# A change to a kernel

A Trainium2 kernel in raw Bass. Each change is traced through the code before it is run; then its result is given, and at the end why.

## The inputs

From the reference program:

~~~python
kernel_name = 'mk_xattn_ffn_d1_seqx_r2_a94c8f'
~~~

The reference program's inputs, by name, type and shape:

~~~text
x: float32 [4, 2048, 512]
ctx_768: float32 [4, 77, 384]
L0_xattn_Wq: float32 [512, 512]
L0_xattn_bq: float32 [512]
L0_xattn_Wk: float32 [384, 512]
L0_xattn_bk: float32 [512]
L0_xattn_Wv: float32 [384, 512]
L0_xattn_bv: float32 [512]
L0_xattn_W1: float32 [512, 1024]
L0_xattn_b1: float32 [1024]
L0_xattn_W2: float32 [1024, 512]
L0_xattn_b2: float32 [512]
L0_ffn_Wg: float32 [8, 512]
L0_ffn_ln_scale: float32 [8, 512]
L0_ffn_ln_bias: float32 [8, 512]
L0_ffn_W1: float32 [8, 512, 128]
L0_ffn_b1: float32 [8, 128]
L0_ffn_W2: float32 [8, 128, 512]
L0_ffn_b2: float32 [8, 512]
~~~

## The kernel

This version passes the check below. Parts that the changes do not touch are left out, as marked.

~~~python
from contextlib import ExitStack
import concourse.bass as bass
from concourse import mybir
F32 = mybir.dt.float32
F32R = mybir.dt.float32r
BF16 = mybir.dt.bfloat16
U32 = mybir.dt.uint32
I32 = mybir.dt.int32
ALU = mybir.AluOpType
ACT = mybir.ActivationFunctionType
AX = mybir.AxisListType.X
P = 128
D = 512
KD = D // P
TD = 384
KT = TD // P
NB = 4
TOK = 2048
M = 77
HEADS = 16
HD = D // HEADS
HG = P // HD
SCALE = float(HD) ** -0.5
F = 1024
MF = F // P
NE = 8
EH = 128
EPS = 1e-5
N = NB * TOK
BLK = 512
SUB = BLK // P
NBLK = N // BLK
BPB = TOK // BLK
SC = HG * M
CH = [103, 103, 102]
CO = [0, 103, 206]
NC = len(CH)
SLOTS = 8
ROW = 516
# ... lines 40 to 45 stand in the diff
        _a, _z = max(M * _h, CO[_c]), min(M * _h + M, CO[_c] + CH[_c])
        if _a < _z:
            PIECES.append((_c, _a - CO[_c], _a - M * _h, _z - _a, _h))
def xattn_moe_kernel(nc, A, out):
    region = nc.dram_tensor("region", [NE * REG + P, ROW], F32).ap()
# ... lines 51 to 53 left out
    def at(name, shape, dt, offset):
        return nc.alloc_sbuf_tensor_at(name, shape, dt, offset=offset)
    def size(shape, dt):
        n = 2 if dt == BF16 else 4
        for s in shape[1:]:
            n *= s
        return (n + 31) // 32 * 32
    def sb(name, shape, dt=F32):
        o = (end[0] + 31) // 32 * 32
        end[0] = o + size(shape, dt)
        return at(name, shape, dt, o), o
    wq, wq_at = sb("wq", [P, 2, KD, D], F32R)
    w1, w1_at = sb("w1", [P, 2, KD, F], F32R)
    w2, w2_at = sb("w2", [P, 2, MF, D], F32R)
    wg, _ = sb("wg", [P, 2, KD, NE], F32R)
    kbd, kbd_at = sb("kbd", [P, 2, KD, SC], F32R)
    vbd, _ = sb("vbd", [P, 2, KD, NC, P], F32R)
# ... lines 71 to 73 left out
    actA, actA_at = sb("actA", [P, 2, KD, BLK], F32R)
    actQ, _ = sb("actQ", [P, 2, KD, BLK], F32R)
    actH, actH_at = sb("actH", [P, 2, SLOTS, BLK], F32R)
    E, E_at = sb("E", [P, KD, SUB, SC])
    xn = [sb(f"xn{i}", [P, D]) for i in range(2)]
    xn_at = xn[0][1]
    xn = [t[0] for t in xn]
    htmp = [sb(f"htmp{i}", [P, BLK]) for i in range(2)]
    htmp_at = htmp[0][1]
    htmp = [t[0] for t in htmp]
    b2bc, _ = sb("b2bc", [P, D])
# ... lines 85 to 90 stand in the diff
    bq, _ = sb("bq", [P, KD])
    bk, _ = sb("bk", [P, KD])
    b1, _ = sb("b1", [P, MF])
    mx, _ = sb("mx", [P, KD * SUB, HG])
    sm, _ = sb("sm", [P, KD, SUB * HG])
    rc, _ = sb("rc", [P, KD, SUB * HG])
    bn, _ = sb("bn", [P, SUB, 6])
    bn2, _ = sb("bn2", [P, SUB, 6])
    mv, _ = sb("mv", [P, SUB, 2])
    mvx, _ = sb("mvx", [P, SUB, 2])
    nw, _ = sb("nw", [P, 3, SUB])
    rx, _ = sb("rx", [P, SUB])
    r1, _ = sb("r1", [P, SUB])
    r2, _ = sb("r2", [P, SUB])
    nmr, _ = sb("nmr", [P, SUB])
    tB, _ = sb("tB", [P, SUB])
    lg, _ = sb("lg", [P, SUB, NE])
    lw, _ = sb("lw", [P, SUB, NE])
    lm, _ = sb("lm", [P, SUB])
    oh, _ = sb("oh", [P, SUB, NE], BF16)
    cum, _ = sb("cum", [P, NE], BF16)
    rk, _ = sb("rk", [P, SUB, NE])
    posf, _ = sb("posf", [P, SUB])
    pos = [sb(f"pos{i}", [P, SUB], U32)[0] for i in range(2)]
    assert end[0] <= nc.sbuf_usable_end, (end[0], nc.sbuf_usable_end)
    xt = lambda s: E[:, s, :, :].rearrange("p a c -> p (a c)")[:, 0:D]
    lgT = E[0:NE, 0, :, :].rearrange("p a c -> p (a c)")[:, D + 64:D + 64 + BLK]
    wk_raw = at("wk_raw", [P, KT, D], F32, E_at)
    wv_raw = at("wv_raw", [P, KT, D], F32, E_at + 4 * KT * D)
    ctxT = at("ctxT", [P, KT, NB * M], F32, E_at + 8 * KT * D)
    wq_raw = at("wq_raw", [P, KD * D], F32, actH_at)
# ... lines 122 to 129 stand in the diff
    bvbc = at("bvbc", [M, D], F32, w1_at + size([P, 2, KD, NB * M], F32) + 24 * D)
# ... lines 131 to 139 stand in the diff
        return at(name, shape, dt, o[0] - size(shape, dt))
    rowB = [sb2(f"rowB{i}", [P, ROW]) for i in range(NROW)]
    assert o[0] <= w2_at + size([P, 2, MF, D], F32)
# ... lines 143 to 156 stand in the diff
    padu = sb2("padu", [P, NE], U32)
    cnt = sb2("cnt", [P, NE])
    cti = sb2("cti", [P, NE], I32)
    ctl = sb2("ctl", [P, NE])
    cinc = sb2("cinc", [P, NE])
    stp = sb2("stp", [P, NE])
    ex = sb2("ex", [1, NT])
    rw = sb2("rw", [1, NT])
    exi = sb2("exi", [1, NT], I32)
    rwi = sb2("rwi", [1, NT], I32)
    assert o[0] <= rows_at[0] + size([P, SUB, ROW], F32)
    jt = at("jt", [1, NT, NE], F32, xn_at)
    ge = at("ge", [1, NT, NE], F32, htmp_at)
    with ExitStack() as ctx:
        bank = [ctx.enter_context(nc.psum_tensor(f"bank{i}", [P, 512], F32)) for i in range(8)]
# ... lines 172 to 178 stand in the diff
        scat = [sem(f"scat{i}") for i in range(2)]
        st_pad = sem("st_pad")
        ld_row = [sem(f"ld_row{i}") for i in range(NROW)]
        st_out = [sem(f"st_out{i}") for i in range(NROW)]
        dve_chain, act_chain, pool_chain = sem("dve_chain"), sem("act_chain"), sem("pool_chain")
        S = {n: sem(n) for n in (
            "pe_k act_k dve_k pe_v dve_vf act_v dve_v pool_zero dve_const "
            "act_wq dve_wq act_w1 dve_w1 act_w2a dve_w2a act_w2b dve_w2b "
# ... lines 187 to 196 stand in the diff
        def attention_tail(b):
            for c in range(NC):
                step("PT", b, 0, c)
            if b:
                step("X2STAT", b - 1)
            for g in range(KD):
                if g + 1 < KD:
                    for c in range(NC):
# ... lines 205 to 228 left out
        for b in range(NBLK):
            last = b == NBLK - 1
            if (b + 1) % BPB == 0 and not last:
                step("KLOAD", (b + 1) // BPB)
            attention_tail(b)
# ... lines 234 to 240 stand in the diff
                    step("DRAIN")
                step("H", b, m)
                if b and m == 0:
                    for s in range(SUB):
# ... lines 245 to 265 left out
            if not last:
                step("Q", b + 1, 0)
                for g in range(KD):
# ... lines 269 to 271 left out
                        step("Y", b, 2)
                    for s in range(SUB):
                        step("S", b + 1, g, s)
                    step("EXP", b + 1, g)
# ... lines 276 to 282 stand in the diff
            if not last:
                step("SUM", b + 1, KD - 1)
            step("Y", b, 3)
        step("X2STAT", NBLK - 1)
        step("DRAIN")
        step("XTT", NBLK - 1)
        for s in range(SUB):
            step("TT", NBLK - 1, s)
        step("ROWTAIL", NBLK - 1)
        step("B1")
        step("L", NBLK - 1)
        step("LT", NBLK - 1)
        step("RK", NBLK - 1)
# ... lines 296 to 310 stand in the diff
            "XT": lambda b, s: (S["dve_xT"], SUB * b + s + 1),
            "Q": lambda b, m: (S["dve_q"], KD * b + m + 1),
            "S": lambda b, g, s: (S["dve_sub"], SUB * (KD * b + g) + s + 1),
            "PT": lambda b, g, c: (S["dve_pt"], NC * (KD * b + g) + c + 1),
# ... lines 315 to 317 left out
            "TT": lambda b, s: (S["dve_tt"], SUB * b + s + 1),
            "L": lambda b: (S["act_l"], b + 1),
            "LT": lambda b: (S["dve_lg"], b + 1),
            "RK": lambda b: (S["dve_rk"], b + 1),
# ... lines 322 to 328 stand in the diff
        bank_of, before, users = {}, {}, [None] * 8
        n = 0
        for kind, *i in sched:
            if kind in freed:
                for _ in range(2 if kind == "B1" else 1):
                    key = (kind, *i)
                    bank_of.setdefault(key, []).append(n % 8)
                    if users[n % 8] is not None:
                        before.setdefault(key, []).append(users[n % 8])
                    users[n % 8] = freed[kind](*i)
                    n += 1
        def own_bank(eng, *key):
            for s, v in before.get(key, []):
                eng.wait_ge(s, v)
            return bank[bank_of[key][0]]
        def of(*key):
            return bank[bank_of[key][0]]
        def split3(a, b):
            return ((a[0], b[0]), (a[0], b[1]), (a[1], b[0]))
        def f32(ap):
            return ap.bitcast(F32)
        counts = {"dve": 0, "act": 0, "pool": 0}
        def dve_link(eng, ins):
            counts["dve"] += 1
            ins.then_inc(dve_chain, 1)
            eng.wait_ge(dve_chain, counts["dve"])
# ... lines 355 to 364 left out
        def issued(ins):
            counts["dve"] += 1
            ins.then_inc(dve_chain, 1)
            return counts["dve"]
        def grouped(ap, n):
            return ap.rearrange("p (h k) -> p h k", h=n)
        def spread(ap, n):
            return ap.unsqueeze(2).to_broadcast([ap.shape[0], ap.shape[1], n])
        def sp_setup(sp):
            sp.dma_start(ctxT[:], A["ctxT"]).then_inc(L["ctx"], 16)
            sp.dma_start(wk_raw[:], A["Wk"]).then_inc(L["wk"], 16)
            small = [(ident[:], A["ident"]), (c_raw[:], A["masks"]), (prio[:], A["prio"]), (base[:], A["base"]),
                     (ids[:], A["ids"]), (bq[:], A["bq"]), (bk[:], A["bk"]), (b1[:], A["b1"]),
                     (wg_raw[:], A["WgT"]), (b2bc[:], A["b2"].to_broadcast([P, D])), (bvbc[:], A["bv"].to_broadcast([M, D]))]
            for dst, src in small:
                sp.dma_start(dst, src).then_inc(L["consts"], 16)
            return len(small)
        NSMALL = 11
        def sp_setup2(sp):
            sp.dma_start(wq_raw[:], A["Wq"]).then_inc(L["wq"], 16)
            sp.dma_start(wv_raw[:], A["Wv"]).then_inc(L["wv"], 16)
            sp.dma_start(w1_raw[:], A["W1"]).then_inc(L["w1"], 16)
            sp.dma_start(w2_raw[0][:], A["W2"][:, 0:MF * D // 2]).then_inc(L["w2a"], 16)
            sp.dma_start(w2_raw[1][:], A["W2"][:, MF * D // 2:]).then_inc(L["w2b"], 16)
        def sp_xload(sp, b):
# ... lines 390 to 394 left out
            src = A["x"][b * BLK:(b + 1) * BLK, :].rearrange("(s p) d -> p s d", p=P)
# ... lines 396 to 405 left out
        def sp_kload(sp, i):
# ... lines 407 to 409 left out
            else:
                sp.wait_ge(S["pe_s"], KD * SUB * BPB * i)
# ... lines 412 to 416 left out
        def sp_vload(sp, i):
# ... lines 418 to 421 left out
            else:
                sp.wait_ge(S["pe_av"], KD * BPB * i)
            for c, r, k, m, h in PIECES:
                for part in range(2):
                    src = v_parts[i, part, k:k + m, :].rearrange("k (g h f) -> k g h f", g=KD, h=HG)[:, :, h, :]
                    sp.dma_start(f32(vbd[r:r + m, part, :, c, HD * h:HD * h + HD]), src).then_inc(ld_v, 16)
        KLOADS, VLOADS = HG * KD, 2 * len(PIECES)
        def sp_vstore(sp, i):
# ... lines 430 to 443 stand in the diff
            sp.wait_ge(scat[0], 16 * SUB * (NBLK // 2))
# ... lines 445 to 450 stand in the diff
            sp.wait_ge(L["tab"], 48)
            sp.dma_start(region[NE * REG:NE * REG + P, :], padrow[:]).then_inc(L["pad0"], 16)
        def pool_setup(pool):
            z = lambda ap: nc.gpsimd.memset(ap, 0.0)
            z(f32(kbd[:])).then_inc(S["pool_zero"], 1)
            z(f32(vbd[:])).then_inc(S["pool_zero"], 1)
            z(rows[0][:, :, D:ROW]).then_inc(S["pool_zero"], 1)
        def dve_setup(dve):
            dve.memset(cum[:], 0.0)
# ... lines 460 to 465 stand in the diff
        def pe_kp(pe, m):
            p = own_bank(pe, "KP", m)
            if m == 0:
                pe.wait_ge(L["ctx"], 16)
                pe.wait_ge(L["wk"], 16)
            for k in range(KT):
                mm = pe.matmul(p[:, 0:NB * M], wk_raw[:, k, P * m:P * m + P], ctxT[:, k, :],
                               start=k == 0, stop=k == KT - 1)
            mm.then_inc(pe_k, 1)
        def act_kp(act, m):
            if m == 0:
                act.wait_ge(L["consts"], 16 * NSMALL)
            act.wait_ge(pe_k, m + 1)
            act.activation(k_hl[:, 0, m, :], of("KP", m)[:, 0:NB * M], ACT.Identity,
                           bias=bk[:, m:m + 1]).then_inc(S["act_k"], 1)
        def dve_kp(dve, m):
            dve.wait_ge(S["act_k"], m + 1)
            dve.scalar_tensor_tensor(k_hl[:, 1, m, :], of("KP", m)[:, 0:NB * M], bk[:, m:m + 1],
                                     f32(k_hl[:, 0, m, :]), ALU.add, ALU.subtract).then_inc(S["dve_k"], 1)
        def pe_vp(pe, i):
            p = own_bank(pe, "VP", i)
            pe.wait_ge(L["wv"], 16)
            for k in range(KT):
                mm = pe.matmul(p[0:M, :], ctxT[:, k, M * i:M * i + M], wv_raw[:, k, :],
                               start=k == 0, stop=k == KT - 1)
            mm.then_inc(pe_v, 1)
        def dve_vp(dve, i):
# ... lines 493 to 495 left out
            dve.tensor_tensor(v_f[i % 2][:], of("VP", i)[0:M, :], bvbc[:], ALU.add).then_inc(S["dve_vf"], 1)
            dve.wait_ge(S["act_v"], i + 1)
            dve.tensor_tensor(v_hl[i % 2][:, 1], v_f[i % 2][:], f32(v_hl[i % 2][:, 0]),
                              ALU.subtract).then_inc(S["dve_v"], 1)
        def act_vp(act, i):
# ... lines 501 to 503 left out
            act.activation(v_hl[i % 2][:, 0], v_f[i % 2][:], ACT.Identity).then_inc(S["act_v"], 1)
        def act_convert(act, w, raw, ld, done):
            act.wait_ge(ld, 16)
            act.activation(w, raw, ACT.Identity).then_inc(done, 1)
        def dve_convert(dve, lo, hi, raw, hi_done, done):
            dve.wait_ge(hi_done, 1)
            dve.tensor_tensor(lo, raw, f32(hi), ALU.subtract).then_inc(done, 1)
        wq_hl = [wq[:, h].rearrange("p k n -> p (k n)") for h in range(2)]
        w1_hl = [w1[:, h].rearrange("p k n -> p (k n)") for h in range(2)]
        w2_hl = [[w2[:, h, MF // 2 * j:MF // 2 * (j + 1)].rearrange("p k n -> p (k n)") for h in range(2)]
                 for j in range(2)]
        def act_conv_wq(act):
            act_convert(act, wq_hl[0], wq_raw[:], L["wq"], S["act_wq"])
        def dve_conv_wq(dve):
            dve_convert(dve, wq_hl[1], wq_hl[0], wq_raw[:], S["act_wq"], S["dve_wq"])
        def act_conv_w12(act):
# ... lines 520 to 522 left out
            act_convert(act, w1_hl[0], w1_raw[:], L["w1"], S["act_w1"])
            act_convert(act, w2_hl[1][0], w2_raw[1][:], L["w2b"], S["act_w2b"])
            act_convert(act, w2_hl[0][0], w2_raw[0][:], L["w2a"], S["act_w2a"])
# ... lines 526 to 565 left out
        def dve_xn(dve, b, s):
# ... lines 567 to 569 left out
            dve.tensor_scalar(xn[s % 2][:], rows[b % 2][:, s, 0:D], mvx[:, s, 0:1], rx[:, s:s + 1],
                              ALU.subtract, ALU.mult).then_inc(S["dve_xn"], 1)
        def pe_xT(pe, b, s):
            p = own_bank(pe, "XT", b, s)
            if b == 0 and s == 0:
                pe.wait_ge(L["consts"], 16 * NSMALL)
            pe.wait_ge(S["dve_xn"], SUB * b + s + 1)
            for k in range(KD):
                mm = pe.transpose(p[:, P * k:P * k + P], xn[s % 2][:, P * k:P * k + P], ident[:])
            mm.then_inc(S["pe_xT"], 1)
        def act_xT(act, b, s):
# ... lines 581 to 583 left out
            act.activation(actA[:, 0, :, P * s:P * s + P], of("XT", b, s)[:].rearrange("p (k t) -> p k t", k=KD),
                           ACT.Identity).then_inc(S["act_xT"], 1)
        def dve_xT(dve, b, s):
# ... lines 587 to 589 left out
            dve.tensor_tensor(actA[:, 1, :, P * s:P * s + P], of("XT", b, s)[:].rearrange("p (k t) -> p k t", k=KD),
                              f32(actA[:, 0, :, P * s:P * s + P]), ALU.subtract).then_inc(S["dve_xT"], 1)
            if s + 2 < SUB:
                dve_xn(dve, b, s + 2)
        def pool_xT(pool, b, s):
            pool.wait_ge(S["dve_xn"], SUB * b + s + 1)
            r = rows[b % 2][:, s, 0:D]
            nc.gpsimd.tensor_tensor(r, r, b2bc[:], ALU.add).then_inc(S["pool_xb"], 1)
        def pe_q(pe, b, m):
# ... lines 599 to 602 left out
            for k in range(KD):
                for j, (w, a) in enumerate(split3([wq[:, h, k, P * m:P * m + P] for h in range(2)],
                                                  [actA[:, h, k, :] for h in range(2)])):
                    mm = pe.matmul(p[:], w, a, start=k == 0 and j == 0, stop=k == KD - 1 and j == 2)
            mm.then_inc(S["pe_q"], 1)
        def act_q(act, b, m):
            act.wait_ge(S["pe_q"], KD * b + m + 1)
# ... lines 610 to 613 left out
        def dve_q(dve, b, m):
            dve.wait_ge(S["act_q"], KD * b + m + 1)
            dve.scalar_tensor_tensor(actQ[:, 1, m, :], of("Q", b, m)[:], bq[:, m:m + 1], f32(actQ[:, 0, m, :]),
                                     ALU.add, ALU.subtract).then_inc(S["dve_q"], 1)
        def pe_s(pe, b, g, s):
# ... lines 619 to 622 left out
            for j, (q, k) in enumerate(split3([actQ[:, h, g, P * s:P * s + P] for h in range(2)],
                                              [kbd[:, h, g, :] for h in range(2)])):
                mm = pe.matmul(p[:, 0:SC], q, k, start=j == 0, stop=j == 2)
            mm.then_inc(S["pe_s"], 1)
        def dve_s(dve, b, g, s):
            dve.wait_ge(S["pe_s"], SUB * (KD * b + g) + s + 1)
# ... lines 629 to 635 left out
        def dve_sub(dve, b, g, s):
            if b and s == 0:
                dve.wait_ge(S["pe_pt"], NC * KD * b)
            dve.wait_ge(S["dve_max"], SUB * (KD * b + g) + s + 1)
            dve.tensor_tensor(grouped(E[:, g, s, :], HG), grouped(of("S", b, g, s)[:, 0:SC], HG),
                              spread(mx[:, SUB * g + s, :], M), ALU.subtract).then_inc(S["dve_sub"], 1)
# ... lines 642 to 658 left out
        def pe_pt(pe, b, g, c):
            p = own_bank(pe, "PT", b, g, c)
            pe.wait_ge(S["pool_p"], KD * b + g + 1)
            for s in range(SUB):
                mm = pe.transpose(p[0:CH[c], P * s:P * s + P], E[:, g, s, CO[c]:CO[c] + CH[c]], ident[:])
            mm.then_inc(S["pe_pt"], 1)
        def act_pt(act, b, g, c):
# ... lines 666 to 670 left out
            if j >= SLOTS:
                act.wait_ge(S["pe_av"], KD * b + (j - SLOTS) // NC + 1)
            act.wait_ge(S["pe_pt"], NC * KD * b + j + 1)
            act.activation(actH[0:CH[c], 0, j % SLOTS, :], of("PT", b, g, c)[0:CH[c], :], ACT.Identity
                           ).then_inc(S["act_pt"], 1)
        def dve_pt(dve, b, g, c):
            j = NC * g + c
            dve.wait_ge(S["act_pt"], NC * KD * b + j + 1)
            dve.tensor_tensor(actH[0:CH[c], 1, j % SLOTS, :], of("PT", b, g, c)[0:CH[c], :],
                              f32(actH[0:CH[c], 0, j % SLOTS, :]), ALU.subtract).then_inc(S["dve_pt"], 1)
        def pe_av(pe, b, g):
            p = own_bank(pe, "AV", b, g)
            pe.wait_ge(ld_v, 16 * VLOADS * (b // BPB + 1))
            for c in range(NC):
                j = NC * g + c
                pe.wait_ge(S["dve_pt"], NC * KD * b + j + 1)
                for i, (v, w) in enumerate(split3([vbd[0:CH[c], h, g, c, :] for h in range(2)],
                                                  [actH[0:CH[c], h, j % SLOTS, :] for h in range(2)])):
                    mm = pe.matmul(p[:], v, w, start=c == 0 and i == 0, stop=c == NC - 1 and i == 2)
            mm.then_inc(S["pe_av"], 1)
        def act_av(act, b, g):
            act.wait_ge(S["pe_av"], KD * b + g + 1)
            act.activation(actA[:, 0, g, :], of("AV", b, g)[:], ACT.Identity).then_inc(S["act_o"], 1)
# ... lines 694 to 697 left out
        def pe_h(pe, b, m):
# ... lines 699 to 701 left out
            for k in range(KD):
                pe.wait_ge(S["dve_o"], KD * b + k + 1)
                for j, (w, a) in enumerate(split3([w1[:, h, k, P * m:P * m + P] for h in range(2)],
                                                  [actA[:, h, k, :] for h in range(2)])):
                    mm = pe.matmul(p[:], w, a, start=k == 0 and j == 0, stop=k == KD - 1 and j == 2)
            mm.then_inc(S["pe_h"], 1)
        def act_h(act, b, m):
# ... lines 709 to 712 left out
            act.activation(htmp[m % 2][:], of("H", b, m)[:], ACT.Relu, bias=b1[:, m:m + 1]).then_inc(S["act_h"], 1)
            act.activation(actH[:, 0, m, :], of("H", b, m)[:], ACT.Relu, bias=b1[:, m:m + 1]).then_inc(S["act_hh"], 1)
# ... lines 715 to 718 left out
        def pe_y(pe, b, s):
# ... lines 720 to 723 left out
            for m in range(MF):
                pe.wait_ge(S["dve_h"], MF * b + m + 1)
                for j, (a, w) in enumerate(split3([actH[:, h, m, P * s:P * s + P] for h in range(2)],
                                                  [w2[:, h, m, :] for h in range(2)])):
                    mm = pe.matmul(p[:], a, w, start=m == 0 and j == 0, stop=m == MF - 1 and j == 2)
            mm.then_inc(S["pe_y"], 1)
        bn2_done = {}
        def dve_y(dve, b, s):
# ... lines 732 to 734 left out
            dve.tensor_tensor(r, of("Y", b, s)[:], r, ALU.add).then_inc(S["dve_x2"], 1)
# ... lines 736 to 751 left out
        def act_x2stat(act, b):
            act.wait_ge(S["dve_s2"], b + 1)
            if b + 1 < NBLK:
                act.wait_ge(S["pe_pt"], NC * KD * (b + 2))
# ... lines 756 to 758 left out
        def pe_tt(pe, b, s):
            p = own_bank(pe, "TT", b, s)
            pe.wait_ge(S["act_xt"], SUB * b + s + 1)
            for k in range(KD):
                mm = pe.transpose(p[:, P * k:P * k + P], xt(s)[:, P * k:P * k + P], ident[:])
            mm.then_inc(S["pe_tt"], 1)
        def act_tt(act, b, s):
            act.wait_ge(S["pe_tt"], SUB * b + s + 1)
            act.activation(actQ[:, 0, :, P * s:P * s + P], of("TT", b, s)[:].rearrange("p (k t) -> p k t", k=KD),
                           ACT.Identity).then_inc(S["act_tt"], 1)
        def dve_tt(dve, b, s):
            dve.wait_ge(S["act_tt"], SUB * b + s + 1)
            dve.tensor_tensor(actQ[:, 1, :, P * s:P * s + P], of("TT", b, s)[:].rearrange("p (k t) -> p k t", k=KD),
                              f32(actQ[:, 0, :, P * s:P * s + P]), ALU.subtract).then_inc(S["dve_tt"], 1)
# ... lines 773 to 790 left out
        def pe_l(pe, b):
# ... lines 792 to 795 left out
            for k in range(KD):
                for j, (w, a) in enumerate(split3([wg[:, h, k, :] for h in range(2)],
                                                  [actQ[:, h, k, :] for h in range(2)])):
                    mm = pe.matmul(p[0:NE, :], w, a, start=k == 0 and j == 0, stop=k == KD - 1 and j == 2)
            mm.then_inc(S["pe_l"], 1)
        def act_l(act, b):
            act.wait_ge(S["pe_l"], b + 1)
            act.activation(lgT, of("L", b)[0:NE, :], ACT.Identity).then_inc(S["act_l"], 1)
        def pe_lt(pe, b):
            p = own_bank(pe, "LT", b)
            pe.wait_ge(S["act_l"], b + 1)
            for s in range(SUB):
                mm = pe.transpose(p[:, NE * s:NE * s + NE], lgT[:, P * s:P * s + P], ident[0:NE, 0:NE])
            mm.then_inc(S["pe_lt"], 1)
        def dve_lt(dve, b):
            dve.wait_ge(S["pe_lt"], b + 1)
            dve.tensor_copy(lg[:], of("LT", b)[:, 0:SUB * NE].rearrange("p (s e) -> p s e", e=NE)
# ... lines 813 to 815 left out
            for f in (lambda: dve.tensor_reduce(lm[:], lg[:], AX, ALU.max),
                      lambda: dve.tensor_tensor(lw[:], lg[:], spread(lm[:], NE), ALU.is_equal),
                      lambda: dve.tensor_tensor(lw[:], lw[:], prio[:], ALU.mult),
# ... lines 819 to 822 left out
            dve.tensor_tensor(oh[:], prio[:], spread(lm[:], NE), ALU.is_equal).then_inc(S["dve_oh"], 1)
        def pe_rk(pe, b):
            p = own_bank(pe, "RK", b)
# ... lines 826 to 831 left out
            for s in range(1, SUB):
                pe.matmul(p[:, NE * s:w], ones[:], o_[:, 0:w - NE * s], start=False, stop=False)
            for s in range(SUB):
                mm = pe.matmul(p[:, NE * s:NE * s + NE], ones[:], cum[:], start=False, stop=s == SUB - 1)
            mm.then_inc(S["pe_rk"], 1)
        def dve_rk(dve, b):
# ... lines 838 to 840 left out
            dve.tensor_tensor(rk[:], of("RK", b)[:, 0:SUB * NE].rearrange("p (s e) -> p s e", e=NE), base[:], ALU.add
                              ).then_inc(S["dve_rk"], 1)
            n1 = issued(dve.tensor_reduce(lw[:, 0, :], oh[:].rearrange("p s e -> p e s"), AX, ALU.add))
# ... lines 844 to 846 left out
            dve.tensor_tensor(cum[:], cum[:], lw[:, 0, :], ALU.add).then_inc(S["dve_cum"], 1)
            dve.wait_ge(dve_chain, n2)
            n3 = issued(dve.tensor_reduce(posf[:], rk[:], AX, ALU.add))
# ... lines 850 to 852 left out
        def pool_scat(pool, b):
            pool.wait_ge(S["dve_pos"], b + 1)
            pool.wait_ge(S["dve_row"], b + 1)
            for s in range(SUB):
                nc.gpsimd.indirect_dma_start(
                    out=region, out_offset=bass.IndirectOffsetOnAxis(ap=pos[b % 2][:, s:s + 1], axis=0),
# ... lines 859 to 886 stand in the diff
            act.activation(e2[:, 0], e2_raw[:], ACT.Identity).then_inc(S["act_e2"], 1)
        def dve_e2conv(dve):
            dve.wait_ge(S["act_e2"], 1)
            dve.tensor_tensor(e2[:, 1], e2_raw[:], f32(e2[:, 0]), ALU.subtract).then_inc(S["dve_e2"], 1)
        def pe_table(pe):
            p = own_bank(pe, "TABLE")
            pe.wait_ge(S["dve_cum"], NBLK)
            pe.matmul(p[:, 0:NE], ones[:], cum[:], start=True, stop=True).then_inc(S["pe_cnt"], 1)
        def dve_table(dve):
            dve.wait_ge(S["pe_cnt"], 1)
            dve.wait_ge(L["tab"], 48)
            dve_link(dve, dve.tensor_copy(cnt[:], of("TABLE")[:, 0:NE]))
            dve_link(dve, dve.tensor_tensor(padf[:], padoff[:], cnt[:], ALU.add))
            dve.tensor_copy(padu[:], padf[:]).then_inc(S["dve_pad"], 1)
            dve_link(dve, dve.tensor_scalar(cti[:], cnt[:], float(P - 1), None, ALU.add))
            dve_link(dve, dve.tensor_scalar(cti[:], cti[:], 7, None, ALU.logical_shift_right))
            dve_link(dve, dve.tensor_copy(ctl[:], cti[:]))
            dve.tensor_scalar(stp[:], ctl[:], -float(P), float(REG), ALU.mult, ALU.add)
            dve_link(dve, dve.tensor_copy(cinc[:], ctl[:]))
            for e in range(1, NE):
                dve_link(dve, dve.tensor_tensor(cinc[:, e:e + 1], cinc[:, e:e + 1], cinc[:, e - 1:e], ALU.add))
            bc = lambda t: t[0:1, :].unsqueeze(1).to_broadcast([1, NT, NE])
            dve_link(dve, dve.tensor_tensor(ge[:], jt[:], bc(cinc), ALU.is_ge))
            dve_link(dve, dve.tensor_reduce(ex[:], ge[:], AX, ALU.add))
            dve_link(dve, dve.tensor_scalar(exi[:], ex[:], float(NE - 1), None, ALU.min))
            dve_link(dve, dve.tensor_tensor(ge[:], ge[:], bc(stp), ALU.mult))
            dve_link(dve, dve.tensor_reduce(rw[:], ge[:], AX, ALU.add))
            dve_link(dve, dve.scalar_tensor_tensor(rw[:], jt[:, :, 0], float(P), rw[:], ALU.mult, ALU.add))
            dve.tensor_scalar(rwi[:], rw[:], float(NE * REG), None, ALU.min).then_inc(S["dve_tab"], 1)
        def pool_table(pool):
            pool.wait_ge(S["dve_pad"], 1)
            for e in range(NE):
                nc.gpsimd.indirect_dma_start(
                    out=region, out_offset=bass.IndirectOffsetOnAxis(ap=padu[:, e:e + 1], axis=0),
                    in_=padrow[:], in_offset=None).then_inc(st_pad, 16)
        regs = {}
        def load_reg(eng, name, ap, hi):
            if name not in regs:
                regs[name] = eng.alloc_register(name)
                eng.wait_ge(S["dve_tab"], 1)
            eng.reg_load(regs[name], ap)
            return eng.snap(regs[name], min_val=0, max_val=hi)
        def expert(eng, who, t):
            return load_reg(eng, f"expert_{who}", exi[0:1, t:t + 1], NE - 1)
        def pick(ap, e):
            return ap[:, bass.ds(e, 1), :].rearrange("p e n -> p (e n)")
        def sp_bload(sp, t):
            if t == 0:
                for i in range(2):
                    sp.wait_ge(scat[i], 16 * SUB * (NBLK // 2))
                sp.wait_ge(st_pad, 16 * NE)
                sp.wait_ge(L["pad0"], 16)
                sp.wait_ge(S["pe_y"], SUB * NBLK)
            if t >= NROW:
                sp.wait_ge(st_out[t % NROW], 16 * (t // NROW))
            r = load_reg(sp, "row", rwi[0:1, t:t + 1], NE * REG)
            sp.dma_start(rowB[t % NROW][:], region[bass.ds(r, P), :]).then_inc(ld_row[t % NROW], 16)
        def dve_bx(dve, t):
            r = rowB[t % NROW]
            dve.wait_ge(ld_row[t % NROW], 16 * (t // NROW + 1))
            if t >= 2:
# ... lines 948 to 962 stand in the diff
            for k in range(KD):
                mm = pe.transpose(p[:, P * k:P * k + P], xh[t % 2][:, P * k:P * k + P], ident[:])
            mm.then_inc(S["b_xT"], 1)
        def act_bx(act, t):
            act.wait_ge(S["b_xT"], t + 1)
            if t >= 2:
                act.wait_ge(S["b_h"], t - 1)
# ... lines 970 to 996 stand in the diff
            pe.transpose(p[:, 0:P], gl[t % 2][:], ident[:]).then_inc(S["b_g"], 1)
        def act_bg(act, t):
            act.wait_ge(S["b_g"], t + 1)
            if t >= 2:
                act.wait_ge(S["b_y"], t - 1)
            act.activation(gT[t % 2][:, 0, :], of("B_G", t)[:, 0:P], ACT.Identity).then_inc(S["b_ghi"], 1)
        def dve_bg(dve, t):
            dve.wait_ge(S["b_ghi"], t + 1)
            dve.tensor_tensor(gT[t % 2][:, 1, :], of("B_G", t)[:, 0:P], f32(gT[t % 2][:, 0, :]), ALU.subtract
                              ).then_inc(S["b_glo"], 1)
        def pe_by(pe, t):
            p = own_bank(pe, "B_Y", t)
# ... lines 1009 to 1022 stand in the diff
            pool.wait_ge(S["b_out"], t + 1)
            r = rowB[t % NROW]
            nc.gpsimd.indirect_dma_start(
                out=out, out_offset=bass.IndirectOffsetOnAxis(ap=r[:, D + 2:D + 3].bitcast(U32), axis=0),
                in_=r[:, 0:D], in_offset=None, bounds_check=N - 1, oob_is_err=False).then_inc(st_out[t % NROW], 16)
        parts = {
# ... lines 1029 to 1039 left out
            "Q": {"pe": pe_q, "act": act_q, "dve": dve_q},
            "S": {"pe": pe_s, "dve": dve_s},
# ... lines 1042 to 1044 left out
            "AV": {"pe": pe_av, "act": act_av, "dve": dve_av},
# ... lines 1046 to 1049 left out
            "TT": {"pe": pe_tt, "act": act_tt, "dve": dve_tt},
            "L": {"pe": pe_l, "act": act_l},
            "ROWTAIL": {"dve": dve_rowtail},
            "DRAIN": {"dve": lambda dve: drain()},
            "LT": {"pe": pe_lt, "dve": dve_lt},
# ... lines 1055 to 1067 stand in the diff
        def walk(eng, who):
            for kind, *i in sched:
                if who in parts[kind]:
                    parts[kind][who](eng, *i)
                if who == "dve":
                    drip(DRIP.get(kind, 0))
        block = ctx.enter_context(nc.Block())
        @block.sync
        def _(sp):
            walk(sp, "sp")
            for i in range(NROW):
                sp.wait_ge(st_out[i], 16 * len(range(i, NT, NROW)))
        @block.gpsimd
        def _(pool):
            walk(pool, "pool")
        @block.scalar
        def _(act):
            walk(act, "act")
        @block.vector
        def _(dve):
            walk(dve, "dve")
        @block.tensor
        def _(pe):
            walk(pe, "pe")
def kernel(**inputs):
    import numpy as np
# ... lines 1094 to 1096 left out
    a = {k: np.asarray(v) for k, v in inputs.items()}
    def chunks(w, k):
        return w.reshape(k, P, -1).transpose(1, 0, 2)
    p = np.arange(P)
    f = np.float32
    dev = {
        "x": a["x"].reshape(N, D),
        "ctxT": chunks(a["ctx_768"].transpose(2, 0, 1).reshape(TD, NB * M), KT),
        "Wq": chunks(a["L0_xattn_Wq"], KD).reshape(P, -1),
        "Wk": chunks(a["L0_xattn_Wk"], KT),
        "Wv": chunks(a["L0_xattn_Wv"], KT),
        "W1": chunks(a["L0_xattn_W1"], KD).reshape(P, -1),
        "W2": chunks(a["L0_xattn_W2"], MF).reshape(P, -1),
        "bq": a["L0_xattn_bq"].reshape(KD, P).T,
        "bk": a["L0_xattn_bk"].reshape(KD, P).T,
        "bv": a["L0_xattn_bv"].reshape(1, D),
        "b1": a["L0_xattn_b1"].reshape(MF, P).T,
        "b2": a["L0_xattn_b2"].reshape(1, D),
        "WgT": chunks(a["L0_ffn_Wg"].T, KD).reshape(P, -1),
        "lns": chunks(a["L0_ffn_ln_scale"].T, KD),
        "lnb": chunks(a["L0_ffn_ln_bias"].T, KD),
        "E1": a["L0_ffn_W1"].reshape(NE, KD, P, EH).transpose(2, 1, 0, 3),
        "Eb1": a["L0_ffn_b1"].reshape(1, NE, EH),
# ... lines 1120 to 1126 stand in the diff
        "padoff": (p[:, None] + REG * np.arange(NE)[None, :]).astype(f),
        "jt": np.broadcast_to(np.arange(NT, dtype=f)[None, :, None], (1, NT, NE)),
    }
    pad = np.zeros((P, ROW), f)
    pad[:, D + 2] = np.full(P, N, np.uint32).view(f)
    dev["padrow"] = pad
    dev = {k: np.ascontiguousarray(v) for k, v in dev.items()}
    nc = _bacc.Bacc("TRN2", target_bir_lowering=False, num_devices=1, dynamic_dma_scratch_size=8192)
    A = {k: nc.dram_tensor(f"in_{k}", v.shape, _mybir.dt.from_np(v.dtype), kind="ExternalInput").ap()
         for k, v in dev.items()}
    out = nc.dram_tensor("out_0", (N, D), F32, kind="ExternalOutput").ap()
    xattn_moe_kernel(nc, A, out)
    r = _run(nc, [{f"in_{k}": v for k, v in dev.items()}], core_ids=[0])
    return r.results[0]["out_0"].reshape(NB, TOK, D)
~~~

## The check

Each version is built for the chip and then run in the instruction-level simulator with its race detector on. The run must end, and the outputs must be finite and agree with the reference within bounds. A version can fail by a data race, a semaphore race, a deadlock, NaN or inf, wrong values, a read of memory that it has not written, or a refusal by the build. The simulator fills memory that was never written with NaN and refuses most reads of bytes that still belong to an earlier tile.

## Change 1, to the kernel above

~~~diff
--- before.py
+++ after.py
@@ -40,6 +40,7 @@
 REG = N + P
 NT = N // P + NE - 1
 NROW = 14
+B2LO = 32
 PIECES = []
 for _h in range(HG):
     for _c in range(NC):
@@ -85,6 +86,7 @@
     ident, _ = sb("ident", [P, P])
     tri, _ = sb("tri", [P, P], BF16)
     ones, _ = sb("ones", [P, P], BF16)
+    sel, _ = sb("sel", [B2LO + 1, P], F32R)
     prio, _ = sb("prio", [P, SUB, NE])
     base, _ = sb("base", [P, SUB, NE])
     ids, _ = sb("ids", [P, N // P], U32)
@@ -122,8 +124,8 @@
     w1_raw = at("w1_raw", [P, KD * F], F32, actH_at + 4 * KD * D)
     w2_raw = [at("w2_raw0", [P, MF * D // 2], F32, actH_at + 4 * KD * D + 4 * KD * F),
               at("w2_raw1", [P, MF * D // 2], F32, rows_at[1])]
-    c_raw = at("c_raw", [P, 2 * P], F32, actA_at)
-    wg_raw = at("wg_raw", [P, KD * NE], F32, actA_at + 8 * P)
+    c_raw = at("c_raw", [P, 3 * P], F32, actA_at)
+    wg_raw = at("wg_raw", [P, KD * NE], F32, actA_at + 12 * P)
     k_hl = at("k_hl", [P, 2, KD, NB * M], F32R, w1_at)
     v_hl = [at(f"v_hl{i}", [M, 2, D], F32R, w1_at + size([P, 2, KD, NB * M], F32) + 8 * D * i) for i in range(2)]
     v_f = [at(f"v_f{i}", [M, D], F32, w1_at + size([P, 2, KD, NB * M], F32) + 16 * D + 4 * D * i) for i in range(2)]
@@ -131,9 +133,9 @@
     e1 = at("e1", [P, KD, NE, EH], F32, wq_at)
     e2_raw = at("e2_raw", [P, NE, D], F32, actA_at)
     e2 = at("e2", [P, 2, NE, D], F32R, w1_at)
-    b2e = at("b2e", [P, NE, D], F32, kbd_at)
-    b1e = at("b1e", [P, NE, EH], F32, kbd_at + 4 * NE * D)
-    assert 4 * NE * (D + EH) <= size([P, 2, KD, SC], F32) + size([P, 2, KD, NC, P], F32)
+    b2e_raw = at("b2e_raw", [B2LO + 1, NE, D], F32, wq_at)
+    b2e = at("b2e", [B2LO + 1, NE, D], F32R, kbd_at)
+    assert 4 * NE * D <= size([P, 2, KD, SC], F32) + size([P, 2, KD, NC, P], F32)
     o = [w2_at]
     def sb2(name, shape, dt=F32):
         o[0] += size(shape, dt)
@@ -143,14 +145,13 @@
     o[0] = E_at
     xh = [sb2(f"xh{i}", [P, D]) for i in range(2)]
     xhT = [sb2(f"xhT{i}", [P, KD, P]) for i in range(2)]
-    hb = [sb2(f"hb{i}", [P, EH]) for i in range(2)]
     gl = [sb2(f"gl{i}", [P, EH]) for i in range(2)]
     gT = [sb2(f"gT{i}", [P, 2, P], F32R) for i in range(2)]
     assert o[0] <= E_at + size([P, KD, SUB, SC], F32)
     o[0] = rows_at[0]
     lns = sb2("lns", [P, KD, NE])
     lnb = sb2("lnb", [P, KD, NE])
-    lnbb = sb2("lnbb", [P, P])
+    b1e = sb2("b1e", [1, NE, EH])
     padrow = sb2("padrow", [P, ROW])
     padoff = sb2("padoff", [P, NE])
     padf = sb2("padf", [P, NE])
@@ -172,7 +173,7 @@
         def sem(name):
             return ctx.enter_context(nc.semaphore(name))
         L = {n: sem(f"ld_{n}") for n in (
-            "consts", "wk", "wv", "ctx", "wq", "w1", "w2a", "w2b", "e1", "e2", "eb", "ln", "tab", "pad0")}
+            "consts", "wk", "wv", "ctx", "wq", "w1", "w2a", "w2b", "e1", "e2", "b2e", "eb", "ln", "tab", "pad0")}
         ld_x = [sem(f"ld_x{i}") for i in range(2)]
         st_k, st_v, ld_k, ld_v = sem("st_k"), sem("st_v0"), sem("ld_k"), sem("ld_v")
         st_vs = [st_v, sem("st_v1")]
@@ -187,10 +188,9 @@
             "dve_xn pool_xb pe_xT act_xT dve_xT pe_q act_q dve_q pe_s dve_max dve_sub act_exp dve_rc pool_p "
             "pe_pt act_pt dve_pt pe_av act_o dve_o pe_h act_h act_hh dve_h pe_y dve_x2 dve_s2 act_xt dve_row "
             "pe_tt act_tt dve_tt pe_l act_l pe_lt dve_lg dve_oh pe_rk dve_rk dve_cum dve_pos "
-            "pe_cnt dve_pad dve_tab dve_e1 pe_b1 dve_b1 act_e2 dve_e2 "
-            "b_xh b_xT b_xTs b_h b_hb b_gl b_g b_ghi b_glo b_y b_out").split()}
+            "pe_cnt dve_pad dve_tab dve_e1 pe_b1 dve_b1 act_e2 dve_e2 act_b2 dve_b2 "
+            "b_xh b_xT b_xTs b_h b_gl b_g b_ghi b_glo b_y b_out").split()}
         pe_k, pe_v = S["pe_k"], S["pe_v"]
-        b_xb = [sem("b_xb0"), sem("b_xb1")]
         sched = []
         def step(kind, *i):
             sched.append((kind, *i))
@@ -234,7 +234,8 @@
             if (b + 1) % BPB == 0 and not last:
                 step("VLOAD", (b + 1) // BPB)
             if last:
-                step("EB_LOAD")
+                step("B2_CONV")
+                step("E1_LOAD")
             for m in range(MF):
                 if b and m == 0:
                     step("XTT", b - 1)
@@ -276,7 +277,7 @@
                     if g:
                         step("SUM", b + 1, g - 1)
                 if b + 2 == NBLK:
-                    step("E1_LOAD")
+                    step("B2_LOAD")
             else:
                 step("Y", b, 2)
                 step("E2_CONV")
@@ -296,15 +297,10 @@
         step("DRAIN")
         step("SCAT", NBLK - 1)
         step("TABLE")
-        for t in range(-2, NT + 1):
-            if t + 2 < NT:
-                step("B_XT", t + 2)
-            if 0 <= t + 1 < NT:
-                step("B_H", t + 1)
-            if 0 <= t - 1:
-                step("B_Y", t - 1)
-            if 0 <= t < NT:
-                step("B_G", t)
+        for t in range(-4, NT):
+            for kind, ahead in (("B_X", 4), ("B_Y", 0), ("B_G", 1), ("B_H", 2), ("B_XT", 3)):
+                if 0 <= t + ahead < NT:
+                    step(kind, t + ahead)
         freed = {
             "KP": lambda m: (S["dve_k"], m + 1),
             "VP": lambda i: (S["dve_vf"], i + 1),
@@ -322,7 +318,7 @@
             "TABLE": lambda: (S["dve_pad"], 1),
             "B1": lambda: (S["dve_b1"], 1),
             "B_XT": lambda t: (S["b_xTs"], t + 1),
-            "B_H": lambda t: (S["b_hb"], t + 1),
+            "B_H": lambda t: (S["b_gl"], t + 1),
             "B_G": lambda t: (S["b_glo"], t + 1),
             "B_Y": lambda t: (S["b_out"], t + 1),
         }
@@ -430,14 +426,12 @@
             sp.wait_ge(S["act_v"], i + 1)
             sp.wait_ge(S["dve_v"], i + 1)
             sp.dma_start(v_parts[i].rearrange("s k f -> k s f"), f32(v_hl[i % 2][:])).then_inc(st_vs[i % 2], 16)
+        def sp_b2load(sp):
+            sp.wait_ge(S["pe_q"], KD * NBLK)
+            sp.dma_start(b2e_raw[:], A["Eb2"].to_broadcast([B2LO + 1, NE, D])).then_inc(L["b2e"], 16)
         def sp_e1load(sp):
-            sp.wait_ge(S["pe_q"], KD * NBLK)
+            sp.wait_ge(S["dve_b2"], 1)
             sp.dma_start(e1[:], A["E1"]).then_inc(L["e1"], 16)
-        def sp_ebload(sp):
-            sp.wait_ge(S["pe_s"], KD * SUB * NBLK)
-            sp.wait_ge(S["pe_av"], KD * NBLK)
-            sp.dma_start(b2e[:], A["Eb2"].to_broadcast([P, NE, D])).then_inc(L["eb"], 16)
-            sp.dma_start(b1e[:], A["Eb1"].to_broadcast([P, NE, EH])).then_inc(L["eb"], 16)
         def sp_e2load(sp):
             sp.wait_ge(S["pe_h"], MF * NBLK)
             sp.dma_start(e2_raw[:], A["E2"]).then_inc(L["e2"], 16)
@@ -445,6 +439,7 @@
             sp.wait_ge(S["pe_xT"], SUB * NBLK)
             sp.dma_start(lns[:], A["lns"]).then_inc(L["ln"], 16)
             sp.dma_start(lnb[:], A["lnb"]).then_inc(L["ln"], 16)
+            sp.dma_start(b1e[:], A["Eb1"]).then_inc(L["eb"], 16)
             sp.dma_start(padrow[:], A["padrow"]).then_inc(L["tab"], 16)
             sp.dma_start(padoff[:], A["padoff"]).then_inc(L["tab"], 16)
             sp.dma_start(jt[:], A["jt"]).then_inc(L["tab"], 16)
@@ -460,6 +455,7 @@
             dve.wait_ge(L["consts"], 16 * NSMALL)
             dve.tensor_copy(tri[:], c_raw[:, 0:P])
             dve.tensor_copy(ones[:], c_raw[:, P:2 * P])
+            dve.tensor_copy(sel[:], c_raw[0:B2LO + 1, 2 * P:3 * P])
             wgr = wg_raw[:].rearrange("p (k e) -> p k e", e=NE)
             dve_link(dve, dve.tensor_copy(wg[:, 0], wgr))
             dve.tensor_tensor(wg[:, 1], wgr, f32(wg[:, 0]), ALU.subtract).then_inc(S["dve_const"], 1)
@@ -859,28 +855,31 @@
                     in_=rows[b % 2][:, s, :], in_offset=None).then_inc(scat[b % 2], 16)
         def pe_b1(pe):
             own_bank(pe, "B1")
+            pe.wait_ge(L["ln"], 32)
+            pe.wait_ge(L["e1"], 16)
             for e in range(NE):
-                pe.wait_ge(S["dve_b1"], 0)
-            pe.wait_ge(S["dve_e1"], 1)
-            for e in range(NE):
-                p = bank[bank_of[("B1",)][e // 4]]
+                p = bank[bank_of[("B1",)][e // 4]][0:1, EH * (e % 4):EH * (e % 4) + EH]
                 for k in range(KD):
-                    mm = pe.matmul(p[:, EH * (e % 4):EH * (e % 4) + EH], lnb[:, k, e:e + 1].to_broadcast([P, P]),
-                                   e1[:, k, e, :], start=k == 0, stop=k == KD - 1)
+                    mm = pe.matmul(p, lnb[:, k, e:e + 1], e1[:, k, e, :], start=k == 0, stop=k == KD - 1)
             mm.then_inc(S["pe_b1"], 1)
         def dve_b1(dve):
-            dve.wait_ge(L["ln"], 32)
-            dve.wait_ge(L["e1"], 16)
-            dve.tensor_copy(lnbb[:], lnb[:, 0, 0:1].to_broadcast([P, P])).then_inc(S["dve_e1"], 1)
             dve.wait_ge(S["pe_b1"], 1)
-            dve.wait_ge(L["eb"], 32)
+            dve.wait_ge(L["eb"], 16)
             for j in range(2):
                 t = b1e[:, 4 * j:4 * j + 4, :].rearrange("p e h -> p (e h)")
-                ins = dve.tensor_tensor(t, bank[bank_of[("B1",)][j]][:], t, ALU.add)
+                ins = dve.tensor_tensor(t, bank[bank_of[("B1",)][j]][0:1, :], t, ALU.add)
             ins.then_inc(S["dve_b1"], 1)
             for k in range(KD):
                 ins = dve.tensor_tensor(e1[:, k], e1[:, k], spread(lns[:, k, :], EH), ALU.mult)
             ins.then_inc(S["dve_e1"], 1)
+        def act_b2conv(act):
+            act.wait_ge(S["pe_av"], KD * NBLK)
+            act.wait_ge(L["b2e"], 16)
+            act.activation(b2e[:], b2e_raw[:], ACT.Identity).then_inc(S["act_b2"], 1)
+        def dve_b2conv(dve):
+            dve.wait_ge(S["act_b2"], 1)
+            lo = b2e[B2LO:B2LO + 1]
+            dve.tensor_tensor(lo, b2e_raw[B2LO:B2LO + 1], f32(lo), ALU.subtract).then_inc(S["dve_b2"], 1)
         def act_e2conv(act):
             act.wait_ge(S["pe_h"], MF * NBLK)
             act.wait_ge(L["e2"], 16)
@@ -948,15 +947,6 @@
                 dve.wait_ge(S["b_xT"], t - 1)
             dve.tensor_scalar(xh[t % 2][:], r[:, 0:D], r[:, D:D + 1], r[:, D + 1:D + 2], ALU.mult, ALU.add
                               ).then_inc(S["b_xh"], 1)
-        def add_b2(eng, who, t):
-            eng.wait_ge(S["b_xh"], t + 1)
-            if t < 2:
-                eng.wait_ge(L["eb"], 32)
-            r = rowB[t % NROW][:, 0:D]
-            eng.tensor_tensor(r, r, pick(b2e, expert(eng, who, t)), ALU.add).then_inc(b_xb[t % 2], 1)
-        def pool_bx(pool, t):
-            if t % 2 == 0:
-                add_b2(pool, "pool", t)
         def pe_bx(pe, t):
             p = own_bank(pe, "B_XT", t)
             pe.wait_ge(S["b_xh"], t + 1)
@@ -970,27 +960,21 @@
             act.activation(xhT[t % 2][:], of("B_XT", t)[:].rearrange("p (k t) -> p k t", k=KD), ACT.Identity
                            ).then_inc(S["b_xTs"], 1)
         def pe_bh(pe, t):
-            p = own_bank(pe, "B_H", t)
+            p = own_bank(pe, "B_H", t)[:, 0:EH]
             pe.wait_ge(S["b_xTs"], t + 1)
             if t == 0:
-                pe.wait_ge(S["dve_e1"], 2)
+                pe.wait_ge(S["dve_e1"], 1)
+                pe.wait_ge(S["dve_b1"], 1)
             e = expert(pe, "pe1", t)
+            pe.matmul(p, f32(sel[0:1, :]), pick(b1e[:], e), start=True, stop=False)
             for k in range(KD):
-                mm = pe.matmul(p[:, 0:EH], xhT[t % 2][:, k, :], pick(e1[:, k], e), start=k == 0, stop=k == KD - 1)
+                mm = pe.matmul(p, xhT[t % 2][:, k, :], pick(e1[:, k], e), start=False, stop=k == KD - 1)
             mm.then_inc(S["b_h"], 1)
-        def dve_bh(dve, t):
-            dve.wait_ge(S["b_h"], t + 1)
-            if t >= 2:
-                dve.wait_ge(S["b_gl"], t - 1)
-            dve.tensor_tensor(hb[t % 2][:], of("B_H", t)[:, 0:EH], pick(b1e, expert(dve, "dve", t)), ALU.add
-                              ).then_inc(S["b_hb"], 1)
-            if t % 2:
-                add_b2(dve, "dve", t)
         def act_bh(act, t):
-            act.wait_ge(S["b_hb"], t + 1)
+            act.wait_ge(S["b_h"], t + 1)
             if t >= 2:
                 act.wait_ge(S["b_g"], t - 1)
-            act.activation(gl[t % 2][:], hb[t % 2][:], ACT.Gelu).then_inc(S["b_gl"], 1)
+            act.activation(gl[t % 2][:], of("B_H", t)[:, 0:EH], ACT.Gelu).then_inc(S["b_gl"], 1)
         def pe_bg(pe, t):
             p = own_bank(pe, "B_G", t)
             pe.wait_ge(S["b_gl"], t + 1)
@@ -1009,14 +993,15 @@
             pe.wait_ge(S["b_glo"], t + 1)
             if t == 0:
                 pe.wait_ge(S["dve_e2"], 1)
+                pe.wait_ge(S["dve_b2"], 1)
             e = expert(pe, "pe2", t)
+            pe.matmul(p[:], sel[:], pick(b2e[:], e), start=True, stop=False)
             for j, (g, w) in enumerate(split3([gT[t % 2][:, h, :] for h in range(2)],
                                               [pick(e2[:, h], e) for h in range(2)])):
-                mm = pe.matmul(p[:], g, w, start=j == 0, stop=j == 2)
+                mm = pe.matmul(p[:], g, w, start=False, stop=j == 2)
             mm.then_inc(S["b_y"], 1)
         def dve_by(dve, t):
             dve.wait_ge(S["b_y"], t + 1)
-            dve.wait_ge(b_xb[t % 2], t // 2 + 1)
             r = rowB[t % NROW][:, 0:D]
             dve.tensor_tensor(r, of("B_Y", t)[:], r, ALU.add).then_inc(S["b_out"], 1)
         def pool_by(pool, t):
@@ -1055,13 +1040,15 @@
             "RK": {"pe": pe_rk, "dve": dve_rk},
             "SCAT": {"pool": pool_scat},
             "E1_LOAD": {"sp": sp_e1load},
-            "EB_LOAD": {"sp": sp_ebload},
             "E2_LOAD": {"sp": sp_e2load},
             "E2_CONV": {"act": act_e2conv, "dve": dve_e2conv},
             "B1": {"pe": pe_b1, "dve": dve_b1},
             "TABLE": {"pe": pe_table, "dve": dve_table, "pool": pool_table},
-            "B_XT": {"sp": sp_bload, "dve": dve_bx, "pool": pool_bx, "pe": pe_bx, "act": act_bx},
-            "B_H": {"pe": pe_bh, "dve": dve_bh, "act": act_bh},
+            "B2_LOAD": {"sp": sp_b2load},
+            "B2_CONV": {"act": act_b2conv, "dve": dve_b2conv},
+            "B_X": {"sp": sp_bload, "dve": dve_bx},
+            "B_XT": {"pe": pe_bx, "act": act_bx},
+            "B_H": {"pe": pe_bh, "act": act_bh},
             "B_G": {"pe": pe_bg, "act": act_bg, "dve": dve_bg},
             "B_Y": {"pe": pe_by, "dve": dve_by, "pool": pool_by},
         }
@@ -1120,7 +1107,8 @@
         "E2": a["L0_ffn_W2"].transpose(1, 0, 2),
         "Eb2": a["L0_ffn_b2"].reshape(1, NE, D),
         "ident": np.eye(P, dtype=f),
-        "masks": np.concatenate([(p[:, None] < p[None, :]).astype(f), np.ones((P, P), f)], 1),
+        "masks": np.concatenate([(p[:, None] < p[None, :]).astype(f), np.ones((P, P), f),
+                                 np.isin(p[:, None], [0, B2LO]).repeat(P, 1).astype(f)], 1),
         "prio": np.broadcast_to((NE - np.arange(NE)).astype(f), (P, SUB, NE)),
         "base": np.broadcast_to((REG * np.arange(NE)).astype(f), (P, SUB, NE)),
         "ids": (p[:, None] + P * np.arange(N // P)[None, :]).astype(np.uint32),
~~~

### Trace

1. Hunks in order.
   - `B2LO = 32`.
   - New `sel` [33, 128] F32R.
   - `c_raw` grows to 3*P, and `wg_raw` moves to `actA_at + 12 * P`.
   - `b2e_raw` at `wq_at`; `b2e` becomes a 33-row F32R at `kbd_at`.
   - `hb` and `lnbb` go; `b1e` [1, NE, EH] sits in the `rows_at[0]` overlay.
   - Semaphores `b2e`, `act_b2`, `dve_b2` arrive; `b_hb` and `b_xb` go.
   - EB_LOAD is replaced by B2_LOAD, B2_CONV and a later E1_LOAD.
   - The expert loop becomes five staggered stages, and B_H is freed by `b_gl`.
   - `pe_b1` and `dve_b1` work on one partition; both biases enter through matmuls; `masks` gets a third block.

2. Main SBUF space, since `sel` adds 512 B per partition. wq, w1 and w2 take 81920. With wg 256, kbd 9856 and vbd 12288 the sum is 104320. The two `rows` buffers are declared in left-out lines; [P, SUB, ROW] each gives 16512, so 120832. actA, actQ and actH bring 186368, E 206080, xn and htmp 214272, b2bc 216320. ident, tri and ones give 217344, sel 217856, prio, base and ids 218368. bq, bk, b1 add 96, mx, sm, rc 768, bn and bn2 192, mv and mvx 64, nw 64, the five statistics 160, lg, lw, lm 288, and oh, cum, rk, posf, pos 320. The end is 220320. The Trainium skill gives 224 KiB active per partition (SBUF page), 229376 B; with the 8192 B scratch of the build call, 221184 remain. About 864 B are left, on the assumed rows size and a start at 0.

3. Overlay at `rows_at[0]`. lns and lnb 256, b1e 4096, padrow 2080, eight [P, NE] tiles 256, four [1, NT] tiles with NT = 71 at 288 each, 1152. That is 7840, and the assert allows 8256. `b2e_raw` needs 8*512*4 = 16384, exactly wq. `b2e` needs 16384 against 9856 + 12288 = 22144.

4. Is `sel` right and written in time? `np.isin(p[:, None], [0, B2LO]).repeat(P, 1)` is (128, 128) with ones in rows 0 and 32. `c_raw` ends at byte 1536, where `wg_raw` now starts. `dve.tensor_copy(sel[:], ...)` precedes the instruction that raises `dve_const`, on the same engine. PE first reads `sel` in B_H(0), after `dve_b1`, a far later DVE increment that follows `dve_link` waits. The first overwrite of actA has its waits in left-out lines; the new read lies before `dve_const` exactly as those of tri and ones do, so no later access is added.

5. Can `b2e_raw` collide with wq or e1? `sp_b2load` waits `pe_q` for 4*16 = 64, the last Q. `act_b2conv` waits `L["b2e"]` 16, and DVE waits `act_b2`. `sp_e1load` then waits `dve_b2` 1, which covers both readers. The e1 DMA starts behind them.

6. Can `b2e` overwrite live kbd or vbd? `act_b2conv` waits only for `pe_av` 64, and the `pe_s` wait has gone. The last AV needs `dve_pt`, which needs `pe_pt`, then `pool_p`, which stands after exp and `dve_sub`, and so after the scores. PE matmuls also complete in program order per the skill's TensorE page. Both buffers are dead.

7. Does B2_CONV hang? In the last block attention_tail comes first in `sched`, so all AV work precedes it on every engine. SP issued B2_LOAD while walking b = 14. ACT raises `act_b2`, DVE raises `dve_b2`, SP continues to E1_LOAD. No KLOAD or VLOAD follows for the last block. E2_LOAD waits only behind this, and nothing ahead of B2_CONV on ACT or DVE depends on it.

8. The low part: `lo = b2e[B2LO:B2LO + 1]`. ACT wrote the rounded value into all 33 rows; DVE replaces row 32 by raw minus rounded. Both SBUF inputs and the output start at partition 32, one quadrant, so the Vector page's hang case for differing quadrants does not arise. Matmul K = 33: row 0 gives hi, row 32 gives lo, rows 1 to 31 are finite times zero. The bias is present once.

9. `pe_b1`: stationary [128, 1], moving [128, 128], output [1, 128] in columns 128*(e % 4). Each start=True clears bits over the bank, but earlier groups there are already finished and their data stays. Eight groups fill two banks of 512 columns. PE waits `ln` 32 and `e1` 16 itself; these were the DVE's waits before the removed copy. DVE then waits `pe_b1` 1, which also orders its scaling of e1 and its reads of lns behind the loads. b1e arrives under `eb` 16, which now has one DMA. `A["Eb1"]` is (1, 8, 128), the tile's shape.

10. Is the b1e DMA safe over rows[0]? It is issued behind `sp.wait_ge(scat[0], 16 * SUB * (NBLK // 2))`, all eight even blocks, and `pe_xT` 64. The last block uses rows[1].

11. Counts of `dve_e1`: the copy that raised it to 1 is gone; the scaling now raises it to 1 and `pe_bh` waits for 1. `dve_b1` 1 covers both additions, since DVE runs its queue in order and the second one increments.

12. B_H accumulation. The K = 1 fp32 matmul has start=True over [128, 128]; four k matmuls follow with start=False and the last stops. All operands are fp32; `sel` is bitcast. B_Y: F32R `sel` and `b2e` start over [128, 512], then three F32R products. Every group begins with a start that covers its whole output. The Trainium skill does not forbid a short K first; the row tiles overlap and PE order holds.

13. Stage order, t = -4: only B_X(0). t = -3: B_X(1), B_XT(0). t = -2: B_X(2), B_H(0), B_XT(1). `dve_bx(2)` waits `b_xT` 1, given in the previous iteration. t = -1: B_X(3), B_G(0), B_H(1), B_XT(2). t = 0: B_X(4), B_Y(0), B_G(1), B_H(2), B_XT(3). B_X(4) waits `b_xT` 3, raised by B_XT(2) just before. Middle t = 10: B_X(14) waits `st_out[0]` 16, the store of tile 0. Last t = 70: only B_Y(70), whose `b_glo` 71 came from B_G(70) at t = 69. No stage waits forward.

14. Double buffers. xhT: `act_bx` waits `b_h` t-1. gl: `act_bh` waits `b_g` t-1; for B_H(2) that is B_G(0), one iteration earlier. gT: `act_bg` waits `b_y` t-1; B_G(2) at t = 1 needs B_Y(0). xh is covered in step 13. hb had its own wait, which leaves with it.

15. Banks: four per full iteration, reused after two. B_H's sole PSUM reader is the Gelu, which raises `b_gl`, its freed entry. B_XT is freed by ACT's copy, B_G by `b_glo` after `b_ghi`, B_Y by `b_out`. B_X has no freed entry and takes no bank.

16. rowB: with add_b2 removed, only `dve_bx` and `dve_by` touch it before the store, on one engine. `dve_by` reads r after `b_y`, and `dve_bx` had waited `ld_row`. The `b_xb` waits leave together with their increments. Every kind in `sched` that changed is in `parts`; EB_LOAD is in neither.

17. Weighing. The riskiest new access is the conversion into `b2e` over kbd and vbd, closed by `act.wait_ge(S["pe_av"], KD * NBLK)`; next comes the e1 load over `b2e_raw`, closed by `sp.wait_ge(S["dve_b2"], 1)`. What remains uncertain is the 864 B space margin, and builder rules for the K = 33 and M = 1 matmuls. The forecast is a pass.

Verdict before the run: it passes the check (chance of passing: 84 in 100).

### Result

The version passed the check.

## Why change 1 passed

A near version was refused by the build:

~~~text
AssertionError: a register-held lhsT / LDWEIGHTS address is not supported with float32 operands
  line 1065, in xattn_moe_kernel: @block.tensor
  line 1067, in _: walk(pe, "pe")
  line 1047, in walk: parts[kind][who](eng, *i)
  line 963, in pe_bh: mm = pe.matmul(p[:, 0:P], pick(e1[:, k], e), xhT[t % 2][:, k, :], start=k == 0, stop=k == KD - 1)
~~~

From that version to this one (the hunks that bear on the fault; 14 others are left out):

~~~diff
--- before.py
+++ after.py
@@ -955,27 +961,31 @@
                            ).then_inc(S["b_xTs"], 1)
         def pe_bh(pe, t):
-            p = own_bank(pe, "B_H", t)
+            p = own_bank(pe, "B_H", t)[:, 0:EH]
             pe.wait_ge(S["b_xTs"], t + 1)
             if t == 0:
                 pe.wait_ge(S["dve_e1"], 1)
+                pe.wait_ge(S["dve_b1"], 1)
             e = expert(pe, "pe1", t)
+            pe.matmul(p, f32(sel[0:1, :]), pick(b1e[:], e), start=True, stop=False)
             for k in range(KD):
-                mm = pe.matmul(p[:, 0:P], pick(e1[:, k], e), xhT[t % 2][:, k, :], start=k == 0, stop=k == KD - 1)
+                mm = pe.matmul(p, xhT[t % 2][:, k, :], pick(e1[:, k], e), start=False, stop=k == KD - 1)
             mm.then_inc(S["b_h"], 1)
         def act_bh(act, t):
-            if t == 0:
-                act.wait_ge(S["dve_b1"], 1)
             act.wait_ge(S["b_h"], t + 1)
             if t >= 2:
-                act.wait_ge(S["b_glo"], t - 1)
-            b1col = b1e[:, bass.ds(expert(act, "act", t), 1)]
-            act.activation(gl[t % 2][:], of("B_H", t)[:, 0:P], ACT.Gelu, bias=b1col).then_inc(S["b_gl"], 1)
-            act.wait_ge(S["b_gl"], t + 1)
+                act.wait_ge(S["b_g"], t - 1)
+            act.activation(gl[t % 2][:], of("B_H", t)[:, 0:EH], ACT.Gelu).then_inc(S["b_gl"], 1)
+        def pe_bg(pe, t):
+            p = own_bank(pe, "B_G", t)
+            pe.wait_ge(S["b_gl"], t + 1)
+            pe.transpose(p[:, 0:P], gl[t % 2][:], ident[:]).then_inc(S["b_g"], 1)
+        def act_bg(act, t):
+            act.wait_ge(S["b_g"], t + 1)
             if t >= 2:
                 act.wait_ge(S["b_y"], t - 1)
-            act.activation(gT[t % 2][:, 0, :], gl[t % 2][:], ACT.Identity).then_inc(S["b_ghi"], 1)
-        def dve_bh(dve, t):
+            act.activation(gT[t % 2][:, 0, :], of("B_G", t)[:, 0:P], ACT.Identity).then_inc(S["b_ghi"], 1)
+        def dve_bg(dve, t):
             dve.wait_ge(S["b_ghi"], t + 1)
-            dve.tensor_tensor(gT[t % 2][:, 1, :], gl[t % 2][:], f32(gT[t % 2][:, 0, :]), ALU.subtract
+            dve.tensor_tensor(gT[t % 2][:, 1, :], of("B_G", t)[:, 0:P], f32(gT[t % 2][:, 0, :]), ALU.subtract
                               ).then_inc(S["b_glo"], 1)
         def pe_by(pe, t):
~~~

The version holds because, in every expert matmul, the operand addressed through a register is the moving one.

The place where that could most easily have broken is `pe_bh`. The expert number is a register value, and `pick(e1[:, k], e)` slices with it. This version writes `pe.matmul(p, xhT[t % 2][:, k, :], pick(e1[:, k], e), ...)`, so the stationary operand has an address fixed at build time. The added bias matmul has stationary `f32(sel[0:1, :])` and moving `pick(b1e[:], e)`. In `pe_by` the stationary operands are `sel[:]` and the `gT` slices, again static, and `b2e` and `e2` are picked as moving operands.

The near version exchanged the two: `pe.matmul(p[:, 0:P], pick(e1[:, k], e), xhT[t % 2][:, k, :], ...)`. That produced the transposed result and needed no later transpose, but it put a float32 register-addressed operand in the stationary slot. The build refused that line: "a register-held lhsT / LDWEIGHTS address is not supported with float32 operands". The rule comes from the message. Keeping `e1` moving leaves the result untransposed, so `pe_bg` transposes `gl`. What a chip would do with the refused form is not run.

The trace in hindsight. No single step decided the case. Steps 5, 6, 12, 13 and 15 close the overlays, accumulation groups, stage order and banks correctly. Step 12 says "All operands are fp32" but never asks which operand `pick` makes register-addressed, the one point the near version failed on.

Step 2 is false in "each gives 16512": one `rows` buffer is 4 * 516 * 4 = 8256 bytes, and two give 16512. Its running total of 120832 and end of 220320 are right. Its assumed start is a guess, but the build's acceptance settles that there was room.

Step 4 rests on left-out lines for the first overwrite of actA, and step 7 partly on the left-out body of `attention_tail`. The pass also settles the doubt over the K = 33 and M = 1 matmuls for the builder and the simulator, not for a chip.

To carry over. When a change adds or reorders matmuls whose slice comes from a register, check which argument holds that slice: with float32 operands this builder refuses it as lhsT, while the same slice as rhs passed here.
